# A change to a kernel

A Trainium2 kernel in Tile for eight cores. Each change is traced through the code before it is run; then its result is given, and at the end why.

## The inputs

From the reference program:

~~~python
kernel_name = 'mk_prb_d1_jaxref_r4_d07222'
~~~

The reference program's inputs, by name, type and shape, before any split over the cores:

~~~text
L0_attn_h_t: bfloat16 [8, 1024, 256]
L0_attn_W_DQ: bfloat16 [256, 32]
L0_attn_b_DQ: bfloat16 [32]
L0_attn_W_UQ: bfloat16 [32, 1024]
L0_attn_b_UQ: bfloat16 [1024]
L0_attn_W_DKV: bfloat16 [256, 32]
L0_attn_b_DKV: bfloat16 [32]
L0_attn_W_UK: bfloat16 [32, 1024]
L0_attn_b_UK: bfloat16 [1024]
L0_attn_W_UV: bfloat16 [32, 1024]
L0_attn_b_UV: bfloat16 [1024]
L0_attn_W_QR: bfloat16 [32, 256]
L0_attn_b_QR: bfloat16 [256]
L0_attn_W_KR: bfloat16 [256, 32]
L0_attn_b_KR: bfloat16 [32]
L0_attn_W_O: bfloat16 [1024, 256]
L0_attn_b_O: bfloat16 [256]
L0_ffn_g_info: bfloat16 [12, 2, 256]
L0_ffn_W_qkv: bfloat16 [256, 768]
L0_ffn_W_proj: bfloat16 [256, 256]
L0_ffn_b_proj: bfloat16 [256]
~~~

## The kernel

This version passes the check below. Parts that the changes do not touch are left out, as marked.

~~~python
import math
import concourse.bass as bass
import concourse.tile as tile
from concourse import mybir
from concourse.masks import make_identity
F32 = mybir.dt.float32
F16 = mybir.dt.float16
BF16 = mybir.dt.bfloat16
I32 = mybir.dt.int32
AF = mybir.ActivationFunctionType
ALU = mybir.AluOpType
AX = mybir.AxisListType
NT = 8
NH = 8
FH = 16
SCALE = 1.0 / math.sqrt(160.0)
EPS = 1e-5
EB = 20
SHIFT = 20.0
SLOT = 904.0
def input_shard_spec():
    return {"L0_attn_h_t": (("core_a", "core_b", "hbm"), None, None)}
def kernel(tc, ins, outs):
    nc = tc.nc
    I = lambda n: ins["L0_attn_" + n]
    J = lambda n: ins["L0_ffn_" + n]
    out = outs[0]
    import contextlib
    with contextlib.ExitStack() as st:
# ... lines 30 to 33 left out
        ps_m = st.enter_context(tc.psum_pool(name="ps_m", bufs=3))
        ps_a = st.enter_context(tc.psum_pool(name="ps_a", bufs=1))
        PE, ACT, DVE = mybir.EngineType.PE, mybir.EngineType.Activation, mybir.EngineType.DVE
        first = contextlib.ExitStack()
        first.enter_context(tc.manual_schedule(engines={PE, ACT}))
        def psm(shape, dt=F32):
            return ps_m.tile(shape, dt, tag="mx", name="mx")
        def psa(shape, dt=F32):
            return ps_a.tile(shape, dt, tag="acc", name="acc")
        x_sb = cp.tile([128, NT, 256], BF16, name="x_sb")
# ... lines 44 to 48 left out
        wqkv = cp.tile([128, 2, 768], BF16, name="wqkv")
        nc.sync.dma_start(out=wqkv[:], in_=J("W_qkv").rearrange("(k p) d -> p k d", p=128))
        eps_t = cp.tile([128, 1], F32, name="eps_t")
        nc.vector.memset(eps_t[:], EPS)
        warm = cp.tile([128, 1], F32, name="warm")
        nc.scalar.activation(out=warm[:], in_=eps_t[:], func=AF.Sqrt)
        wt0 = ep.tile([128, 2, 1024], BF16, tag="E", bufs=EB, name="wt0")
        wt1 = ep.tile([128, 2, 1024], BF16, tag="E", bufs=EB, name="wt1")
# ... lines 57 to 64 left out
        wcat = cp.tile([128, 2, 160], BF16, name="wcat")
        for i, n in enumerate(("W_DKV", "W_KR", "W_DKV", "W_KR", "W_DQ")):
            nc.sync.dma_start(out=wcat[:, :, 32 * i:32 * i + 32], in_=I(n).rearrange("(k p) d -> p k d", p=128))
        qg = cp.tile([128, 256], BF16, name="qg")
        nc.sync.dma_start(out=qg[:], in_=J("g_info")[0, 0:1, :].broadcast_to([128, 256]))
        bkv = cp.tile([128, 1], BF16, name="bkv")
        for i, n in enumerate(("b_DKV", "b_KR", "b_DKV", "b_KR")):
            nc.sync.dma_start(out=bkv[32 * i:32 * i + 32, :], in_=I(n).rearrange("(d o) -> d o", o=1))
        bdq = cp.tile([32, 1], BF16, name="bdq")
        nc.sync.dma_start(out=bdq[:], in_=I("b_DQ").rearrange("(d o) -> d o", o=1))
        bkvr = cp.tile([1, 32], BF16, name="bkvr")
        nc.sync.dma_start(out=bkvr[:], in_=I("b_DKV").rearrange("(o d) -> o d", o=1))
        wo = ep.tile([128, NH, 256], BF16, tag="E", bufs=EB, name="wo")
        nc.sync.dma_start(out=wo[:], in_=I("W_O").rearrange("(h p) d -> p h d", p=128))
        wpj = cp.tile([128, 2, 256], BF16, name="wpj")
        nc.sync.dma_start(out=wpj[:], in_=J("W_proj").rearrange("(k p) d -> p k d", p=128))
        brow = cp.tile([1, 2, 256], BF16, name="brow")
        nc.sync.dma_start(out=brow[:, 0, :], in_=I("b_O").rearrange("(o d) -> o d", o=1))
        nc.sync.dma_start(out=brow[:, 1, :], in_=J("b_proj").rearrange("(o d) -> o d", o=1))
        id16 = cp.tile([128, 128], F16, name="id16")
        make_identity(nc, id16[:])
        wqp = cp.tile([128, 2, 2, FH, 32], BF16, name="wqp")
        nc.gpsimd.memset(wqp[:].bitcast(F32), 0.0)
        idb = cp.tile([128, 128], BF16, name="idb")
        make_identity(nc, idb[:])
        id32 = cp.tile([128, 128], F32, name="id32")
        make_identity(nc, id32[:])
        ones = cp.tile([1, 128], F16, name="ones")
        nc.vector.memset(ones[:], 1.0)
        oneb = cp.tile([1, 128], BF16, name="oneb")
        nc.vector.memset(oneb[:], 1.0)
        mEO = cp.tile([128, 2], F32, name="mEO")
# ... lines 97 to 99 left out
        mv = cp.tile([128, NT, 2], F32, name="mv")
        std = cp.tile([128, NT], F32, name="std")
        rstd = cp.tile([128, NT], F32, name="rstd")
        nmr = cp.tile([128, NT], F32, name="nmr")
        xn = ep.tile([128, NT, 256], F16, tag="E", bufs=EB, name="xn")
        xnT = cp.tile([128, 2, 1024], F16, name="xnT")
        for n in range(NT):
            stt = wp.tile([128, 6], F32, tag="bn", bufs=4, name="bn")
            nc.vector.bn_stats(out=stt[:], in_=x_sb[:, n, :])
            nc.vector.bn_aggr(out=mv[:, n, :], in_=stt[:])
        c1 = cp.tile([128, 1], F32, name="c1")
# ... lines 111 to 113 left out
        cEO = cp.tile([128, 2], F32, name="cEO")
# ... lines 115 to 119 left out
        for n in (0, 1, 2, 3, 4, 5, 6, 7):
            eng = nc.vector if n in (0, 1, 2, 6) else nc.gpsimd
            eng.tensor_scalar(out=xn[:, n, :], in0=x_sb[:, n, :], scalar1=rstd[:, n:n + 1],
                              scalar2=nmr[:, n:n + 1], op0=ALU.mult, op1=ALU.add)
        def wq_pad(g, qk):
            nc.gpsimd.tensor_copy(
                out=wqp[:, qk, :, 4 * g:4 * g + 4, 0:16],
                in_=wqkv[:, :, qk * 256 + 64 * g:qk * 256 + 64 * g + 64].rearrange("p k (h d) -> p k h d", d=16))
        wq_pad(0, 1)
        wq_pad(0, 0)
        uqT = cp.tile([128, NH, 34], BF16, name="uqT")
        ukT = cp.tile([128, NH, 34], BF16, name="ukT")
        uvT = cp.tile([128, NH, 34], BF16, name="uvT")
        aw = cp.tile([33, NH, 64], F16, name="aw")
        nw = cp.tile([128, 2, 256], F16, name="nw")
        biasb = cp.tile([128, 256], F16, name="biasb")
        def f_wT(src, dst, r):
            p = psm([128, NH, 34], BF16)
            for h in range(NH):
                nc.tensor.transpose(out=p[:, h, 0:r], in_=src[0:r, h * 128:(h + 1) * 128], identity=idb[0:r, 0:r])
            nc.scalar.copy(out=dst[:, :, 0:r], in_=p[:, :, 0:r])
        def f_aw():
            p = psm([33, NH, 32])
            for h in range(NH):
                nc.tensor.matmul(out=p[:, h, :], lhsT=uqT[:, h, 0:33], rhs=ukT[:, h, 0:32], start=True, stop=True)
            nc.vector.tensor_scalar(out=aw[:, :, 0:32], in0=p[:], scalar1=SCALE, scalar2=None, op0=ALU.mult)
            nc.gpsimd.tensor_scalar(out=aw[:, :, 32:64], in0=wqr[0:33, 0:256].rearrange("p (h d) -> p h d", d=32),
                                    scalar1=SCALE, scalar2=0.0, op0=ALU.mult, op1=ALU.add)
        def f_nw(c):
            p = psm([128, 256])
            for j in range(4):
                h = 4 * c + j
                nc.tensor.matmul(out=p[32 * j:32 * j + 32, :], lhsT=uvT[:, h, 0:32], rhs=wo[:, h, :],
                                 start=True, stop=True)
            nc.vector.tensor_copy(out=nw[:, c, :], in_=p[:])
        def f_biasb():
            p = psm([128, 256])
            for h in range(NH):
                nc.tensor.matmul(out=p[:], lhsT=uvT[:, h, 32:33].broadcast_to([128, 128]), rhs=wo[:, h, :], start=(h == 0),
                                 stop=False)
            for i in range(2):
                nc.tensor.matmul(out=p[:], lhsT=oneb[:], rhs=brow[:, i, :], start=False, stop=(i == 1))
            nc.vector.tensor_copy(out=biasb[:], in_=p[:])
        def tr_quarter(u):
            pt = psm([128, 2, 256], F16)
            for j in range(2):
                for k in range(2):
                    nc.tensor.transpose(out=pt[:, k, j * 128:(j + 1) * 128],
                                        in_=xn[:, 2 * u + j, k * 128:(k + 1) * 128], identity=id16[:])
            nc.vector.tensor_copy(out=xnT[:, :, u * 256:(u + 1) * 256], in_=pt[:])
        qT = cp.tile([128, 4, 1024], F16, name="qT")
        kE = cp.tile([128, 4, 1024], F16, name="kE")
        kO = cp.tile([128, 4, 1024], F16, name="kO")
        def ffn_qk(g, qk, lo, w, act=False, dst=None, pool=psm, pm=False):
            sl = slice(lo, lo + w)
            q_, e_, o_ = dst or (qT[:, g, :], kE[:, g, :], kO[:, g, :])
            p = pool([128, 512])
            for k in range(2):
                nc.tensor.matmul(out=p[:, 0:w], lhsT=wqp[:, qk, k, 4 * g:4 * g + 4, :], rhs=xnT[:, k, sl],
                                 start=(k == 0), stop=(k == 1))
            if qk == 0:
                nc.vector.tensor_scalar(out=q_[:, sl], in0=p[:, 0:w], scalar1=c1[:], scalar2=None, op0=ALU.add)
            else:
                if pm:
                    kt = wp.tile([128, 256], F16, tag="kt", name="kt")
                    nc.vector.tensor_copy(out=kt[:], in_=p[:, 0:w])
                    for i, o in enumerate((e_, o_)):
                        nc.gpsimd.tensor_scalar(out=o[:, sl], in0=kt[:], scalar1=mEO[:, i:i + 1],
                                                scalar2=cEO[:, i:i + 1], op0=ALU.mult, op1=ALU.add)
                    return
                nc.vector.tensor_scalar(out=e_[:, sl], in0=p[:, 0:w], scalar1=mEO[:, 0:1], scalar2=cEO[:, 0:1],
                                        op0=ALU.mult, op1=ALU.add)
                if act:
                    nc.scalar.activation(out=o_[:, sl], in_=p[:, 0:w], func=AF.Identity, scale=mEO[:, 1:2],
                                         bias=cEO[:, 1:2])
                else:
                    nc.vector.tensor_scalar(out=o_[:, sl], in0=p[:, 0:w], scalar1=mEO[:, 1:2], scalar2=cEO[:, 1:2],
                                            op0=ALU.mult, op1=ALU.add)
        stage = {}
        def f_up(qk, u):
            if not stage:
                stage[0] = ep.tile([128, 2, 1024], F16, tag="E", bufs=EB, name="stage")
            p = psm([128, 256])
            for k in range(2):
                nc.tensor.matmul(out=p[:], lhsT=wqkv[:, k, qk * 256 + 128:qk * 256 + 256], rhs=xnT[:, k, u * 256:u * 256 + 256],
                                 start=(k == 0), stop=(k == 1))
            nc.vector.tensor_copy(out=stage[0][:, qk, u * 256:u * 256 + 256], in_=p[:])
        def f_fill(i):
            g = 2 + i % 2
            t, a = ((kE, cEO[:, 0:1]), (kO, cEO[:, 1:2]), (qT, c1[:]))[i // 2]
            nc.gpsimd.tensor_scalar(out=t[:, g, :], in0=wqp[:, 0].rearrange("p k h d -> p (k h d)"), scalar1=0.0, scalar2=a, op0=ALU.mult, op1=ALU.add)
        def f_sc(qk):
            for h in range(8):
                t = qT if qk == 0 else kO if h % 2 else kE
                j = 32 * (h % 4)
                nc.sync.dma_start(out=t[j:j + 16, 2 + h // 4, :], in_=stage[0][16 * h:16 * h + 16, qk, :])
        def quarter(u):
            tr_quarter(u)
            f_wT(wuq, uqT, 33)
            f_wT(wuk, ukT, 32)
            ffn_qk(0, 1, 256 * u, 256, act=(u == 0))
            ffn_qk(0, 0, 256 * u, 256)
            f_wT(wuv, uvT, 33)
        def ffn_block(chunks):
            return [("f", g, c, kp, eo) for g in range(4) for c in chunks for kp in range(4) for eo in range(2)]
        def mla_block(q0, nq):
            nk = 512 // nq
            return [("m", q0, nq, hp, k0, nk) for hp in range(4) for k0 in range(0, NT, nk)]
        seq = (ffn_block((0, 1)) + ffn_block((2,)) + mla_block(0, 256) + ffn_block((3,))[:16] + mla_block(256, 256) +
               ffn_block((3,))[16:] + mla_block(512, 256) + mla_block(768, 128) + mla_block(896, 128))
        E = {}
        S = {}
        def s_half(m):
            if m % 2 == 0:
                E[m // 2] = ep.tile([128, 2, 1024], BF16, tag="E", bufs=EB, name="E")
            et = E[m // 2]
            chain = seq[m][0] == "m" and seq[m][2] == 256 and seq[m][4] >= 4
            if not chain:
                S[m % 2] = ps_s.tile([128, 1024], F32, tag="s", name="s")
            sc = S[m % 2]
            if seq[m][0] == "f":
                _, g, c, kp, eo = seq[m]
                kk = kE if eo == 0 else kO
                v = sc[:].rearrange("p (j b q) -> p j b q", j=2, b=2)
                for b in range(2):
                    kb = 2 * kp + b
                    for j in range(2):
                        nc.tensor.matmul(out=v[:, j, b, :], lhsT=kk[64 * j:64 * j + 64, g, kb * 128:(kb + 1) * 128],
                                         rhs=qT[64 * j:64 * j + 64, g, c * 256:(c + 1) * 256], start=True, stop=True)
                nc.scalar.activation(out=et[:, m % 2, :], in_=sc[:], func=AF.Exp, scale=0.25)
            else:
                _, q0, nq, hp, k0, nk = seq[m]
                v = sc[:].rearrange("p (j b q) -> p j b q", j=2, b=nk)
                kk, ko = (kd, 512) if chain else (k2, 0)
                if not chain:
                    for j in range(2):
                        rs = slice(64 * j, 64 * j + 64)
                        nc.tensor.matmul(out=v[:, j, :, :], lhsT=oneK[rs, :],
                                         rhs=mq[rs, hp, None, q0 % 512:q0 % 512 + nq].broadcast_to([64, nk, nq]),
                                         start=True, stop=False, skip_group_check=True)
                for i in range(nk):
                    ks = slice((k0 + i) * 128 - ko, (k0 + i + 1) * 128 - ko)
                    for j in range(2):
                        rs = slice(64 * j, 64 * j + 64)
                        nc.tensor.matmul(out=v[:, j, i, :], lhsT=kk[rs, ks], rhs=q2[rs, hp, q0:q0 + nq],
                                         start=False, stop=True, skip_group_check=True)
                nc.scalar.activation(out=et[:, m % 2, :], in_=sc[:], func=AF.Exp)
        accs = {}
        zall = cp.tile([128, 16, 4, 2, 2], F32, name="zall")
        def av_ffn(m):
            _, g, c, kp, eo = seq[m]
            et = E[m // 2][:, eo, :].rearrange("p (j b q) -> p j b q", j=2, b=2)
            first = kp == 0 and eo == 0
            last = kp == 3 and eo == 1
            if first:
                accs["a"] = psa([128, 512])
            acc = accs["a"][:, 0:272].rearrange("p (h q s d) -> p h q s d", h=4, q=2, s=2)
            for b in range(2):
                kb = 2 * kp + b
                for j in range(2):
                    hd = 2 * j + eo
                    for qb in range(2):
                        nc.tensor.matmul(out=acc[:, hd, qb, :, :], lhsT=et[:, j, b, qb * 128:(qb + 1) * 128],
                                         rhs=va[:, kb, 4 * g + hd, :, :],
                                         start=(first and b == 0 and j == 0 and qb == 0),
                                         stop=(last and b == 1 and j == 1 and qb == 1), skip_group_check=True)
            if eo == 1:
                E.pop(m // 2)
            if last:
                return norm_ffn(g, c)
            return None
        def out_of_psum(w):
            f = wp.tile([128, 272], F32, tag="fa", bufs=3, name="fa")
            nc.vector.tensor_copy(out=f[:, 0:w], in_=accs["a"][:, 0:w])
            return f
        def norm_ffn(g, c):
            fs = out_of_psum(272)[:].rearrange("p (h q s d) -> p h q s d", h=4, q=2, s=2)
            z = zall[:, 4 * g + c, :, :, :]
            nc.gpsimd.tensor_copy(out=z, in_=fs[:, :, :, :, 16])
            zc = wp.tile([128, 4, 2, 2], F32, tag="zc", name="zc")
            nc.gpsimd.tensor_scalar(out=zc[:], in0=fs[:, :, :, :, 16], scalar1=1e-30, scalar2=0.0, op0=ALU.max, op1=ALU.add)
            def norm():
                zr = wp.tile([128, 4, 2, 2], F32, tag="zr", name="zr")
                nc.vector.reciprocal(out=zr[:], in_=zc[:])
                nc.gpsimd.tensor_tensor(out=zr[:], in0=zr[:],
                                        in1=selq[:, None, 2 * c:2 * c + 2, :].broadcast_to([128, 4, 2, 2]), op=ALU.mult)
                o1 = wp.tile([128, 4, 2, 2, 16], F32, tag="o1", name="o1")
                nc.gpsimd.tensor_tensor(out=o1[:], in0=fs[:, :, :, :, 0:16],
                                        in1=zr[:, :, :, :, None].broadcast_to([128, 4, 2, 2, 16]), op=ALU.mult)
                nc.gpsimd.tensor_tensor(
                    out=of[:, 2 * c:2 * c + 2, 64 * g:64 * g + 64].rearrange("p q (h d) -> p h q d", d=16),
                    in0=o1[:, :, :, 0, :], in1=o1[:, :, :, 1, :], op=ALU.add)
            return norm
        uns = {}
        def av_mla(m):
            _, q0, nq, hp, k0, nk = seq[m]
# ... lines 316 to 319 left out
            if hp == 0 and k0 == 0:
                uns[q0] = wp.tile([128, 2, 256], F16, tag="un", bufs=5, name="un")
# ... lines 322 to 331 left out
            if m % 2 == 1:
                E.pop(m // 2)
            if not last:
                return None
            hq = hp // 2
            eng = nc.gpsimd if m < 191 else nc.vector
            ft = out_of_psum(w)
            fs = ft[:, 0:w].rearrange("p (h q d) -> p h q d", h=4, q=nb)
            def norm():
                zr = wp.tile([128, 4, nb], F32, tag="zr2", name="zr2")
                nc.vector.reciprocal(out=zr[:], in_=fs[:, :, :, 32])
                eng.tensor_tensor(
                    out=uns[q0][:, 0:nb, 128 * hq:128 * hq + 128].rearrange("p q (h d) -> p h q d", d=32),
                    in0=fs[:, :, :, 0:32], in1=zr[:, :, :, None].broadcast_to([128, 4, nb, 32]), op=ALU.mult)
            return q0, nb, hq, norm
        def rsqrt(x, shape, tag, eng):
            y = cp.tile(shape, F32, name=tag + "y")
            t = cp.tile(shape, F32, name=tag + "t")
# ... lines 350 to 359 left out
        wg = cp.tile([128, 2, 48], F16, name="wg")
        ss = cp.tile([128, NT, FH], F32, name="ss")
        vraw = cp.tile([128, NT, 256], F16, name="vraw")
        bkvr16 = cp.tile([1, 48], F16, name="bkvr16")
        sims = cp.tile([128, 3, NT], F32, name="sims")
        vm = cp.tile([128, NT, 34], F16, name="vm")
        mall = cp.tile([128, 8, 2], F32, name="mall")
        selk = cp.tile([128, NT, 2], F32, name="selk")
        selq = cp.tile([128, NT, 2], F32, name="selq")
        unsel = cp.tile([128, NT, 2], F32, name="unsel")
        va = cp.tile([128, NT, FH, 2, 17], BF16, name="va")
        of = cp.tile([128, NT, 256], F16, name="of")
# ... lines 372 to 374 left out
        def f_wg0():
            qgf = wp.tile([128, 256], F32, tag="qgf", bufs=1, name="qgf")
            nc.gpsimd.tensor_tensor(out=qgf[:], in0=qg[:], in1=qg[:], op=ALU.mult)
            tmps.append(qgf)
            for k in range(2):
                tmp = wp.tile([128, 256], F32, tag="wgt", name="wgt")
                nc.gpsimd.tensor_tensor(out=tmp[:], in0=wqkv[:, k, 0:256], in1=qg[:], op=ALU.mult)
                tmps.append(tmp)
        def f_wg1():
            qss = wp.tile([128, FH], F32, tag="qss", bufs=1, name="qss")
            nc.vector.tensor_reduce(out=qss[:], in_=tmps[0][:].rearrange("p (h d) -> p h d", d=16), axis=AX.X, op=ALU.add)
            tmps.append(rsqrt(qss, [128, FH], "qg", nc.gpsimd))
            for k in range(2):
                nc.gpsimd.tensor_copy(out=wg[:, k, 16:48], in_=wcat[:, k, 0:32])
            nc.vector.memset(bkvr16[:], 0.0)
            nc.vector.tensor_copy(out=bkvr16[:, 16:48], in_=bkvr[:])
        def f_wg2():
            for k in range(2):
                tmr = wp.tile([128, FH], F32, tag="wgr", name="wgr")
                nc.vector.tensor_reduce(out=tmr[:], in_=tmps[1 + k][:].rearrange("p (h d) -> p h d", d=16), axis=AX.X, op=ALU.add)
                nc.vector.tensor_tensor(out=wg[:, k, 0:16], in0=tmr[:], in1=tmps[3][:], op=ALU.mult)
        def f_sim(n):
# ... lines 397 to 408 left out
            qv = wp.tile([128, 256], F16, tag="qv", bufs=3, name="qv")
            nc.vector.tensor_copy(out=qv[:], in_=p[:])
            sqs[n] = wp.tile([128, 256], F32, tag="sq", bufs=6, name="sq")
            nc.gpsimd.tensor_tensor(out=sqs[n][:], in0=qv[:], in1=qv[:], op=ALU.mult)
        def f_simr(n):
            nc.vector.tensor_reduce(out=ss[:, n, :], in_=sqs[n][:].rearrange("p (h d) -> p h d", d=16), axis=AX.X,
                                    op=ALU.add)
        def f_v(n):
            p = psm([128, 256])
            for k in range(2):
                nc.tensor.matmul(out=p[:], lhsT=xnT[:, k, n * 128:(n + 1) * 128], rhs=wqkv[:, k, 512:768],
                                 start=(k == 0), stop=(k == 1))
            nc.vector.tensor_copy(out=vraw[:, n, :], in_=p[:])
        rns = []
        def f_simq():
            rns.append(rsqrt(ss, [128, NT, FH], "rn", nc.gpsimd))
        def f_simx():
            pd = pdt[0]
            cs = cp.tile([128, NT, FH], F32, name="cs")
# ... lines 428 to 432 left out
            mm = cp.tile([128, 2], F32, name="mm")
# ... lines 434 to 439 left out
        mg = cp.tile([128, 2], F32, name="mg")
        m22 = cp.tile([2, 2], F32, name="m22")
        ones32 = cp.tile([2, 128], F32, name="ones32")
        mp = {}
        def f_mask0():
            nc.vector.tensor_reduce(out=mg[:], in_=mall[:].rearrange("p r f -> p f r"), axis=AX.X, op=ALU.max)
        def f_mask1():
            pt = psm([2, 128])
            nc.tensor.transpose(out=pt[:], in_=mg[:], identity=id32[:])
            m2 = cp.tile([2, 1], F32, name="m2")
            nc.vector.tensor_reduce(out=m2[:], in_=pt[:], axis=AX.X, op=ALU.max)
            nc.vector.tensor_scalar(out=m22[:], in0=id32[0:2, 0:2], scalar1=m2[:], scalar2=None, op0=ALU.mult)
        def f_mask2():
            pt = psm([128, 2])
            nc.tensor.matmul(out=pt[:], lhsT=ones32[:], rhs=m22[:], start=True, stop=True)
            ma = cp.tile([128, 2], F32, name="ma")
            nc.vector.tensor_copy(out=ma[:], in_=pt[:])
            thr = cp.tile([128, 1], F32, name="thr")
# ... lines 458 to 465 left out
            for n in range(NT):
                nc.gpsimd.tensor_copy(out=va[:, n, :, :, 16], in_=selk[:, n, None, :].broadcast_to([128, FH, 2]))
                for s in range(2):
                    eng = nc.vector if (s == 0 and (n < 2 or n % 2 == 0)) or (s == 1 and n < 1) else nc.gpsimd
                    eng.tensor_scalar(out=va[:, n, :, s, 0:16],
                                      in0=vraw[:, n, :].rearrange("p (h d) -> p h d", d=16),
                                      scalar1=selk[:, n, s:s + 1], scalar2=0.0, op0=ALU.mult, op1=ALU.add)
            nc.vector.tensor_scalar(out=unsel[:], in0=selq[:], scalar1=0.25, scalar2=None, op0=ALU.is_lt)
        k2 = cp.tile([128, 1024], F16, name="k2")
        kd = cp.tile([128, 512], F16, name="kd")
        oneK = cp.tile([128, 128], F16, name="oneK")
        mq = cp.tile([128, 4, 512], F16, name="mq")
        cq = cp.tile([33, 1024], F16, name="cq")
        q2 = cp.tile([128, 4, 1024], F16, name="q2")
        def f_memsets():
            nc.gpsimd.memset(ones32[:], 1.0)
            nc.gpsimd.memset(cq[32:33, :], 1.0)
            nc.gpsimd.memset(oneK[:].bitcast(F32), 0.0)
            for j in range(2):
                nc.gpsimd.memset(oneK[64 * j:64 * j + 1, :], 1.0)
            for i in range(4):
                nc.gpsimd.memset(mq[:, i, :].bitcast(F32), 0.0)
            nc.gpsimd.memset(vm[:, :, 32:34], 1.0)
        def f_k(u):
            sl = slice(u * 256, (u + 1) * 256)
            p = psm([128, 256])
            for k in range(2):
                nc.tensor.matmul(out=p[:], lhsT=wcat[:, k, 0:128], rhs=xnT[:, k, sl], start=(k == 0), stop=(k == 1))
            nc.vector.tensor_scalar(out=k2[:, sl], in0=p[:], scalar1=bkv[:], scalar2=None, op0=ALU.add)
            if u >= 2:
                so = slice((u - 2) * 256, (u - 1) * 256)
                nc.vector.scalar_tensor_tensor(out=kd[:, so], in0=p[:], scalar=bkv[:], in1=k2[:, so], op0=ALU.add,
                                               op1=ALU.subtract)
        def f_c(u):
            sl = slice(u * 256, (u + 1) * 256)
            p = psm([32, 256])
            for k in range(2):
                nc.tensor.matmul(out=p[:], lhsT=wcat[:, k, 128:160], rhs=xnT[:, k, sl], start=(k == 0), stop=(k == 1))
            nc.vector.tensor_scalar(out=cq[0:32, sl], in0=p[:], scalar1=bdq[:], scalar2=None, op0=ALU.add)
        def f_q(hp, c):
            sl = slice(c * 256, (c + 1) * 256)
            p = psm([128, 256])
            nc.tensor.matmul(out=p[:], lhsT=aw[:, 2 * hp:2 * hp + 2, :], rhs=cq[:, sl], start=True, stop=True)
            nc.vector.tensor_copy(out=q2[:, hp, sl], in_=p[:])
        nmT = cp.tile([NH, 512], F16, name="nmT")
        nmq = {}
        def f_max(qb, hp, t):
            if qb not in nmq:
                nmq[qb] = wp.tile([128, NH, 2], F32, tag="nm2", name="nm2")
            nm2 = nmq[qb]
            qs, ts = slice(qb * 128, qb * 128 + 128), slice(t * 512, (t + 1) * 512)
            ps = {}
            for j in range(2):
                ps[j] = psm([128, 512])
                rs = slice(64 * j, 64 * j + 64)
                nc.tensor.matmul(out=ps[j][:], lhsT=q2[rs, hp, qs], rhs=k2[rs, ts], start=True, stop=True)
            for j in range(2):
                nc.vector.tensor_reduce(out=nm2[:, 2 * hp + j, t:t + 1], in_=ps[j][:], axis=AX.X, op=ALU.max, negate=True)
        nms = {}
        def f_nm(qb):
            nms[qb] = wp.tile([128, NH], F16, tag="nm", name="nm")
            with nc.allow_low_precision(reason="softmax shift rounded to fp16"):
                nc.vector.tensor_reduce(out=nms[qb][:], in_=nmq[qb][:], axis=AX.X, op=ALU.min)
        def f_maxT(qb):
            pt = psm([NH, 128], F16)
            nc.tensor.transpose(out=pt[:], in_=nms[qb][:], identity=id16[:])
            nc.vector.tensor_copy(out=nmT[:, qb % 4 * 128:qb % 4 * 128 + 128], in_=pt[:])
        def f_maxD(c):
            dl = slice(c % 2 * 256, c % 2 * 256 + 256)
            for hp in range(4):
                for j in range(2):
                    nc.sync.dma_start(out=mq[64 * j:64 * j + 1, hp, dl], in_=nmT[2 * hp + j:2 * hp + j + 1, dl])
        flag = cp.tile([1, 1], I32, name="flag")
        gd = {}
        def f_guard1():
            g1 = ep.tile([128, 4, 256], F32, tag="E", bufs=EB, name="g1")
# ... lines 542 to 551 left out
            ok = cp.tile([128, 1], F32, name="ok")
            nc.vector.tensor_reduce(out=ok[:], in_=a, axis=AX.X, op=ALU.min)
            gd["ok"] = ok
        def f_guard2():
            pt = psm([1, 128])
            nc.tensor.transpose(out=pt[:], in_=gd["ok"][:], identity=id32[:])
            mn = cp.tile([1, 1], F32, name="mn")
            nc.vector.tensor_reduce(out=mn[:], in_=pt[:], axis=AX.X, op=ALU.min)
            nc.vector.tensor_scalar(out=flag[:], in0=mn[:], scalar1=0.5, scalar2=None, op0=ALU.is_lt)
        def f_guard3():
            bad = nc.values_load(flag[0:1, 0:1], engines=(mybir.EngineType.PE, mybir.EngineType.Activation,
                                                          mybir.EngineType.DVE))
            with tc.If(bad > 0, preferred_fallthrough_block=False):
                pA, pB = psm([128, 512]), psm([128, 512])
                mb = ep.tile([128, 2, 1024], BF16, tag="E", bufs=EB, name="mb")
                sm = ep.tile([128, 1024], F32, tag="E", bufs=EB, name="fsm")
                ee = ep.tile([128, 2, 1024], F16, tag="E", bufs=EB, name="fe")
                w = wp.tile([128, 128], F32, tag="fbw", bufs=1, name="fbw")
                sc = wp.tile([128, 4], F32, tag="fsc", bufs=1, name="fsc")
                o0 = wp.tile([128, 16], F32, tag="fo0", bufs=1, name="fo0")
# ... lines 572 to 577 left out
                for g in range(4):
                    for j in range(4):
                        rs = slice(64 * (j // 2), 64 * (j // 2) + 64)
                        kk = kO if j % 2 else kE
                        h = 4 * g + j
                        for n in range(NT):
                            for s in range(2):
# ... lines 585 to 604 left out
                                if s == 0:
                                    nc.vector.tensor_scalar(out=o0[:], in0=pB[:, 0:16], scalar1=sc[:, 3:4], scalar2=None,
                                                            op0=ALU.mult)
                                else:
                                    nc.vector.scalar_tensor_tensor(out=of[:, n, 16 * h:16 * h + 16], in0=pB[:, 0:16],
                                                                   scalar=sc[:, 3:4], in1=o0[:], op0=ALU.mult, op1=ALU.add)
        parts = {}
        ots = {}
        uts = {}
        def f_ofT(n):
            pt = psm([128, 2, 128], F16)
            for k in range(2):
                nc.tensor.transpose(out=pt[:, k, :], in_=of[:, n, k * 128:(k + 1) * 128], identity=id16[:])
            ots[n] = wp.tile([128, 2, 128], F16, tag="ot", bufs=3, name="ot")
            nc.vector.tensor_copy(out=ots[n][:], in_=pt[:])
        def f_unT(q0, qb, k):
            pt = psm([128, 128], F16)
            nc.tensor.transpose(out=pt[:], in_=uns[q0][:, qb, k * 128:(k + 1) * 128], identity=id16[:])
            uts[q0 // 128 + qb, k] = wp.tile([128, 128], F16, tag="ut", bufs=6, name="ut")
            nc.vector.tensor_copy(out=uts[q0 // 128 + qb, k][:], in_=pt[:])
        def mm_ffn(p, n):
            for k in range(2):
                nc.tensor.matmul(out=p[:], lhsT=ots[n][:, k, :], rhs=wpj[:, k, :], start=(k == 0),
                                 stop=(k == 1))
        def mm_mla(p, n):
            for k in range(2):
                nc.tensor.matmul(out=p[:], lhsT=uts[n, k][:], rhs=nw[:, k, :], start=(k == 0),
                                 stop=(k == 1))
        def f_xb(i):
            parts[i] = ep.tile([128, 4, 256], F32, tag="E", bufs=EB, name="part")
            nc.gpsimd.tensor_tensor(out=parts[i][:], in0=x_sb[:, 4 * i:4 * i + 4, :],
                                    in1=biasb[:, None, :].broadcast_to([128, 4, 256]), op=ALU.add)
        def f_part(n):
            p = psm([128, 256])
            (mm_mla if n < 4 else mm_ffn)(p, n)
            nc.vector.tensor_tensor(out=parts[n // 4][:, n % 4, :], in0=p[:], in1=parts[n // 4][:, n % 4, :], op=ALU.add)
        def f_out(n):
            p = psm([128, 256])
            (mm_ffn if n < 4 else mm_mla)(p, n)
            res = wp.tile([128, 256], BF16, tag="res", bufs=3, name="res")
            nc.vector.tensor_tensor(out=res[:], in0=p[:], in1=parts[n // 4][:, n % 4, :], op=ALU.add)
            rv = ep.tile([128, 8, 256], BF16, tag="E", bufs=EB, name="rv")
            with tc.collective(replica_groups=[list(range(8))], shared_outs=[rv[:]], sems=1) as cc:
                (recv,) = cc.sems
                cc.remote_dma_broadcast_einops(rv[:], res[:], remote_sem=recv, repeat="R p f -> S p R f")
                cc.wait_inc(recv, 16, acquire=[rv[:]])
            nc.sync.dma_start(out=out.rearrange("r (p n) d -> p r n d", n=NT)[:, :, n, :], in_=rv[:])
        class Job:
            def __init__(self, slot, dl, pe, banks, dve, f, mode=128, tol=120, key=None, after=(), gap=1, pool=0):
                self.slot, self.dl, self.pe, self.banks, self.dve, self.f, self.mode, self.tol = (
                    slot, dl, pe, banks, dve, f, mode, tol)
                self.key, self.after, self.gap, self.pool = key, after, gap, pool
            def ready(self, m):
                return (self.slot <= m and all(k in done and done[k] + self.gap <= m for k in self.after)
                        and all(avail.get(k, 0) < M["pe"] + 300 for k in self.after))
        jobs = []
        done = {}
        avail = {}
        def add(*a, **k):
            jobs.append(Job(*a, **k))
        M = dict(pe=0.0, dve=0.0, mode=64, exp=[-904.0, -904.0], bank=[0.0] * 3, acc=0.0, pool=3000.0, av=0, patience=0)
        def switch(mode):
            if M["mode"] != mode:
                M["pe"] += 109
                M["mode"] = mode
        def dve_ops(t, costs):
            for c in costs:
                M["dve"] = max(M["dve"], t + 190) + c
            return M["dve"]
        def fits(j, limit):
            t = M["pe"]
            if j.banks:
                t = max(t, sorted(M["bank"])[j.banks - 1] + 140)
                if t - M["pe"] > M["patience"]:
                    return False
            sw = 0 if M["mode"] == j.mode or not j.pe else 109 * (2 if j.mode == 128 else 1)
            return t + sw + j.pe <= limit + j.tol
        def run(j):
            if j.pe:
                switch(j.mode)
            if j.banks:
                M["pe"] = max(M["pe"], sorted(M["bank"])[j.banks - 1] + 140)
            M["pe"] += j.pe
            j.f()
            done[j.key] = M["m"]
            end = dve_ops(M["pe"], j.dve)
            if j.pool:
                M["pool"] = max(M["pool"], end) + j.pool
                avail[j.key] = M["pool"] + 150
            if j.banks:
                bk = sorted(M["bank"])
                for i in range(j.banks):
                    bk[i] = end if j.banks == 1 else end - 600 * (j.banks - 1 - i)
                M["bank"] = bk
        QM, LAG, BATCH = 64, 6, 2
        first_slot = {0: 96, 1: 128, 2: 160, 3: 176}
        for u in range(1, 4):
            add(2 * u - 2, 2 * u, 260, 1, [330], lambda u=u: tr_quarter(u))
            add(2 * u - 2, 2 * u, 280, 1, [330, 330], lambda u=u: ffn_qk(0, 1, 256 * u, 256))
        add(2, 7, 280, 1, [330], lambda: ffn_qk(0, 0, 256, 256))
        for n in range(NT):
            add(4, 20, 380, 1, [330], lambda n=n: f_sim(n), tol=250, key=("sim", n), after=["wg"], pool=625)
            add(5 + n, 99, 0, 0, [335], lambda n=n: f_simr(n), key=("simr", n), after=[("sim", n)], gap=1)
        add(0, 99, 0, 0, [160, 160], f_simq, key="simq", after=[("simr", n) for n in range(NT)], gap=0, pool=3500)
        add(0, 99, 0, 0, [200, 200, 70, 70, 70, 100, 330], f_simx, key="simx", after=["simq"], gap=1)
        add(4, 99, 0, 0, [], lambda: [wq_pad(1, qk) for qk in (1, 0)])
        add(0, 2, 0, 0, [335, 130, 130, 60, 60], f_wg1, key="wg1", pool=1900)
        add(2, 9, 0, 0, [335, 335, 80, 80], f_wg2, key="wg", after=["wg1"])
        for i in range(6):
            add(13 + i, 0, 0, 0, [], lambda i=i: f_fill(i), key=("fill", i), after=["wg1"], pool=1085)
        add(12, 99, 0, 0, [], f_memsets)
        for u in range(4):
            add(9 + u, 16 + 2 * u - 1, 280, 1, [330, 330], lambda u=u: ffn_qk(1, 1, 256 * u, 256))
        add(8, 15, 280, 1, [330], lambda: ffn_qk(1, 0, 0, 256))
        add(12, 23, 280, 1, [330], lambda: ffn_qk(1, 0, 256, 256))
        for qk in (1, 0):
            for u in range(4):
                add(8, 27, 280, 1, [330], lambda qk=qk, u=u: f_up(qk, u), key=("up", qk, u))
            add(8, 29, 0, 0, [], lambda qk=qk: f_sc(qk), key=("sc", qk), after=[("up", qk, u) for u in range(4)] + [("fill", i) for i in range(6)])
        for n in range(NT):
            add(10 + n, 22 + n, 280, 1, [330], lambda n=n: f_v(n), tol=200, key=("v", n))
        MK = 16
        add(MK, 99, 0, 0, [85], f_mask0, key="m0", after=["simx"], gap=5)
        add(MK + 1, 32, 60, 1, [200, 130], f_mask1, key="m1", after=["m0"])
        add(MK + 2, 34, 60, 1, [70, 130, 200, 80, 80, 18, 18, 196, 196, 196, 196, 196, 80], f_mask2, key="m2", after=["m1"] + [("v", n) for n in range(NT)], pool=5000)
        add(20, 34, 150, 1, [330], f_aw, key="aw")
        add(46, 90, 300, 1, [330], lambda: f_nw(0), tol=200, key="nw0")
        add(47, 90, 300, 1, [330], lambda: f_nw(1), tol=200, key="nw1")
        add(48, 94, 1310, 1, [330], f_biasb, tol=700, key="biasb")
        for u in range(4):
            add(16 + u, 40, 280, 1, [330, 330], lambda u=u: f_k(u), key=("k", u))
        for u in range(4):
            add((18, 40, 62, 80)[u], (40, 60, 82, 100)[u], 280, 1, [330], lambda u=u: f_c(u), key=("c", u))
        fq0 = {0: 22, 1: 50, 2: 72, 3: 90}
        for c in range(4):
            for hp in range(4):
                add(fq0[c] + hp, fq0[c] + 20, 150, 1, [330], lambda hp=hp, c=c: f_q(hp, c), key=("q", hp, c),
                    mode=QM, after=["aw", ("c", c)])
        for g in range(2):
            add(46 + 3 * g, 62 + 8 * g, 280, 1, [330], lambda g=g: ffn_qk(g, 0, 512, 256))
            add(80 + g, (111, 119)[g], 280, 1, [330], lambda g=g: ffn_qk(g, 0, 768, 256))
        add(99, 0, 0, 0, [], lambda: f_xb(0), key="xb0", after=["biasb"])
        add(140, 0, 0, 0, [], lambda: f_xb(1), key="xb1")
        maxes = [(qb, hp, t) for qb in range(NT) for hp in range(4) for t in range(2)]
        def first_av(a):
            return seq[a][3] == 0 and seq[a][4] == 0 if seq[a][0] == "f" else seq[a][3] % 2 == 0 and seq[a][4] == 0
        def s_cost(m):
            return 262 if m > 191 or seq[m][0] == "f" or seq[m][2] == 256 and seq[m][4] >= 4 else 524
        def run_av(m):
            a = M["av"]
            M["av"] += 1
            switch(128)
            if seq[a][0] == "f":
                _, g, c, kp, eo = seq[a]
                if first_av(a):
                    M["pe"] = max(M["pe"], M["acc"] + 140)
                M["pe"] += 205
                last = av_ffn(a)
                if last:
                    M["acc"] = dve_ops(M["pe"], [348])
                    M["pool"] = max(M["pool"], M["acc"]) + 350
                    avail["fs", a], done["fs", a] = M["pool"] + 150, m
                    add(m + 1, 0, 0, 0, [169], last, key=("rec", a), after=[("fs", a)], pool=1250)
                    if g == 3 and c == 3:
                        add(m + 2, 0, 0, 0, [270] * 4 + [200] * 3 + [335], f_guard1, key="g1", after=[("rec", a)])
                        add(m + 5, 0, 60, 1, [198, 69], f_guard2, key="g2", after=["g1"], gap=3)
                        add(m + 7, 0, 0, 0, [], f_guard3, key="g3", after=["g2"], gap=2)
                        for n in range(NT):
                            add(m + 8 + n, 0, 90, 1, [198], lambda n=n: f_ofT(n), key=("oT", n), after=["g3"])
                            add(m + 9 + n, 0, 270, 1, [335],
                                (lambda n=n: f_out(n)) if n < 4 else (lambda n=n: f_part(n)),
                                key=("end" if n < 4 else "part", n),
                                after=[("oT", n), "xb1"] + ([("part", n)] if n < 4 else []))
                return last
            if first_av(a):
                M["pe"] = max(M["pe"], M["acc"] + 140)
            M["pe"] += 205
            fin = av_mla(a)
            if fin:
                M["acc"] = dve_ops(M["pe"], [348])
                avail["fs", a], done["fs", a] = M["acc"] + 150, m
                q0, nb, hq, norm = fin
                add(m + 1, 0, 0, 0, [110] if a < 191 else [110, 335], norm, key=("rec", a), after=[("fs", a)],
                    pool=625 * (a < 191))
                for qb in range(nb):
                    n = q0 // 128 + qb
                    add(m + 1, 0, 50, 1, [140], lambda q0=q0, qb=qb, hq=hq: f_unT(q0, qb, hq), key=("uT", n, hq), after=[("rec", a)])
                    if hq == 1:
                        add(m + 2, 0, 270, 1, [335],
                            (lambda n=n: f_part(n)) if n < 4 else (lambda n=n: f_out(n)),
                            key=("part" if n < 4 else "end", n),
                            after=[("uT", n, 0), ("uT", n, 1), "xb0"]
                            + ([] if n < 4 else [("part", n)]))
            return fin is not None
        def filler():
            if M["av"] < 192 and not first_av(M["av"]) and "a" in accs and M["mode"] == 128:
                nc.tensor.matmul(out=accs["a"][:, 272:400], lhsT=kE[:, 0, 0:128], rhs=qT[:, 0, 0:128], start=False, stop=False,
                                 skip_group_check=True)
                M["pe"] += 66
        quarter(0)
        f_wg0()
        first.close()
        st.enter_context(tc.manual_schedule(engines={PE, ACT, DVE}))
        for m in range(192):
            M["m"] = m
            while "m2" in done and m - M["av"] > 2 * (EB - 2 - ("biasb" not in done) - (m >= 96) - (m >= 136) - 3 * (m > 160)):
                run_av(m)
            while True:
                late = [j for j in jobs if j.dl and j.dl <= m]
                if not late:
                    break
                j = next((j for j in late if all(k in done and avail.get(k, 0) < M["pe"] + 300 for k in j.after)), None)
                if j is None:
                    break
                jobs.remove(j)
                run(j)
            switch(64)
            M["pe"] = max(M["pe"], M["exp"][-2] + 140) + s_cost(m)
            if seq[m][0] == "m":
                assert ("mD", seq[m][1] // 256) in done
                assert all(("q", hp, seq[m][1] // 256) in done for hp in range(4))
            s_half(m)
            M["exp"].append(max(M["exp"][-1], M["pe"] + 190) + SLOT)
            ncost = s_cost(m + 1)
            limit = max(M["exp"][-1] - 190, M["exp"][-2] + 140 + ncost) - ncost
            eff = 0
            def try_job(js, tol):
                for j in js:
                    if j.pe == 0 or fits(j, limit + tol):
                        jobs.remove(j)
                        run(j)
                        return 600 if j.pe else 1
                return 0
            def av_time():
                a = M["av"]
                if avail.get("m2", 1e9) > M["pe"] or a > m - 2 or a > 191:
                    return None
                return max(M["pe"], M["acc"] + 140) if first_av(a) else M["pe"]
            def try_av():
                t = av_time()
                if t is None or t - M["pe"] > M["patience"]:
                    return 0
                if t + 205 + (109 if M["mode"] == 128 else 218) > limit + 40:
                    return 0
                run_av(m)
                return 1
            def try_max(ahead):
                if not maxes or m < 24:
                    return 0
                qb, hp, t = maxes[0]
                c = qb // 2
                if ("q", hp, c) not in done or ("k", 3) not in done:
                    return 0
                left = len(maxes) - 16 * (3 - c)
                forced = m + left + 7 >= first_slot[c]
                behind = 64 - len(maxes) < aim(m)
                if not forced and not (behind or ahead and M["dve"] < limit):
                    return 0
                if forced and took[0] >= 1:
                    return 0
                job = Job(0, 0, 270, 2, [598, 598], lambda: f_max(qb, hp, t), mode=64)
                if not forced and (M["dve"] > limit + 1200 or not fits(job, limit + (100 if behind else 0))):
                    return 0
                took[0] += 1
                maxes.pop(0)
                run(job)
                if hp == 3 and t == 1:
                    add(m + 1, first_slot[c] - 5, 0, 0, [85], lambda qb=qb: f_nm(qb), key=("nm", qb))
                    add(m + 2, first_slot[c] - 4, 60, 1, [67], lambda qb=qb: f_maxT(qb), key=("mT", qb),
                        after=[("nm", qb)])
                    if qb % 2 == 1:
                        add({2: 113, 3: 145}.get(c, 0), first_slot[c] - 3, 0, 0, [], lambda c=c: f_maxD(c),
                            key=("mD", c), after=[("mT", qb - 1), ("mT", qb)])
                return 512
            def aim(m):
                pts = ((0, 0), (34, 0), (158, 64), (999, 64))
                for (a, u), (e, v) in zip(pts, pts[1:]):
                    if a <= m < e:
                        return u + (v - u) * (m - a) / (e - a)
            took = [0]
            def ready_jobs():
                r = [j for j in jobs if j.ready(m)]
                r.sort(key=lambda j: (not (j.key and j.key[0] in ("sim", "simr")), j.dl or 0, j.slot))
                return r
            while try_job([j for j in ready_jobs() if j.pe == 0], 0):
                pass
            M["patience"] = 60
            free = limit - M["pe"]
            r = ready_jobs()
            hot = [j for j in r if j.key in ("m1", "m2") or j.dl and j.dl <= m + 2 or m - j.slot > 14]
            navs = m - 1 - M["av"] if av_time() is not None else 0
            if (M["mode"] == 128 or hot or navs >= BATCH or not navs) and (free >= 218 + 410 or hot or not navs):
                while True:
                    r = ready_jobs()
                    hot = [j for j in r if j.pe == 0 or j.key in ("m1", "m2") or j.dl and j.dl <= m + 2 or m - j.slot > 14]
                    x = try_job(hot, 150)
                    if not x and m - M["av"] > LAG:
                        x = try_av()
                    x = x or try_job(r, 0) or try_av()
                    if not x and M["mode"] == 128:
                        M["patience"] = 400
                        x = try_av() or try_job(ready_jobs(), 0)
                    if not x:
                        break
                    eff += x
            M["patience"] = 60
            while True:
                x = try_max(False) or try_max(True)
                if not x:
                    M["patience"] = 2000
                    x = try_max(False)
                if not x:
                    break
                eff += x
            while try_job([j for j in ready_jobs() if j.pe == 0], 0):
                pass
            if eff < 500 and "a" in accs:
                filler()
        M["m"] = 1000
        while M["av"] < 192 or jobs:
            if M["av"] < 192:
                run_av(192)
            while True:
                M["m"] += 10
                j = next((j for j in jobs if j.ready(M["m"])), None)
                if j is None:
                    M["pe"] += 100 * (M["av"] == 192)
                    break
                jobs.remove(j)
                run(j)
        print("MODEL", *[round(x) for x in M["exp"][2:]])
~~~

## The check

Each version is built for the chip and then run in the instruction-level simulator with its race detector on. The run must end, and the outputs must be finite and agree with the reference within bounds. A version can fail by a data race, a semaphore race, a deadlock, NaN or inf, wrong values, a read of memory that it has not written, or a refusal by the build. The simulator fills memory that was never written with NaN and refuses most reads of bytes that still belong to an earlier tile. Tile gives a tile its slot at its first write; tiles of one tag take their slots in the order in which the code first writes them, while other ready work may be reordered; a deadlock over slots is found when the kernel is built.

## Change 1, to the kernel above

~~~diff
--- before.py
+++ after.py
@@ -226,7 +226,7 @@
             nk = 512 // nq
             return [("m", q0, nq, hp, k0, nk) for hp in range(4) for k0 in range(0, NT, nk)]
         seq = (ffn_block((0, 1)) + ffn_block((2,)) + mla_block(0, 256) + ffn_block((3,))[:16] + mla_block(256, 256) +
-               ffn_block((3,))[16:] + mla_block(512, 256) + mla_block(768, 128) + mla_block(896, 128))
+               ffn_block((3,))[16:] + mla_block(512, 256) + mla_block(768, 256))
         E = {}
         S = {}
         def s_half(m):
@@ -696,7 +696,7 @@
                 for i in range(j.banks):
                     bk[i] = end if j.banks == 1 else end - 600 * (j.banks - 1 - i)
                 M["bank"] = bk
-        QM, LAG, BATCH = 64, 6, 2
+        QM, LAG, BATCH, LATE, OVER = 64, 6, 4, 20, 40
         first_slot = {0: 96, 1: 128, 2: 160, 3: 176}
         for u in range(1, 4):
             add(2 * u - 2, 2 * u, 260, 1, [330], lambda u=u: tr_quarter(u))
@@ -768,7 +768,7 @@
                     if g == 3 and c == 3:
                         add(m + 2, 0, 0, 0, [270] * 4 + [200] * 3 + [335], f_guard1, key="g1", after=[("rec", a)])
                         add(m + 5, 0, 60, 1, [198, 69], f_guard2, key="g2", after=["g1"], gap=3)
-                        add(m + 7, 0, 0, 0, [], f_guard3, key="g3", after=["g2"], gap=2)
+                        add(m + 7, 0, 0, 0, [], f_guard3, key="g3", after=["g2", ("mD", 3)], gap=3)
                         for n in range(NT):
                             add(m + 8 + n, 0, 90, 1, [198], lambda n=n: f_ofT(n), key=("oT", n), after=["g3"])
                             add(m + 9 + n, 0, 270, 1, [335],
@@ -844,7 +844,7 @@
                 t = av_time()
                 if t is None or t - M["pe"] > M["patience"]:
                     return 0
-                if t + 205 + (109 if M["mode"] == 128 else 218) > limit + 40:
+                if t + 205 + (109 if M["mode"] == 128 else 218) > limit + OVER:
                     return 0
                 run_av(m)
                 return 1
@@ -893,7 +893,7 @@
             r = ready_jobs()
             hot = [j for j in r if j.key in ("m1", "m2") or j.dl and j.dl <= m + 2 or m - j.slot > 14]
             navs = m - 1 - M["av"] if av_time() is not None else 0
-            if (M["mode"] == 128 or hot or navs >= BATCH or not navs) and (free >= 218 + 410 or hot or not navs):
+            if (M["mode"] == 128 or hot or navs >= BATCH or not navs) and (free >= 218 + 410 or m - M["av"] > LATE and free >= 218 + 160 or hot or not navs):
                 while True:
                     r = ready_jobs()
                     hot = [j for j in r if j.pe == 0 or j.key in ("m1", "m2") or j.dl and j.dl <= m + 2 or m - j.slot > 14]
~~~

### Trace

1. Hunks in order.
   - `seq`: the two 128-wide MLA blocks at 768 and 896 become `mla_block(768, 256)`. It touches the `s` PSUM tiles, `mq`, `q2`, `kd`, and tags `un`, `fa`, `ut`.
   - `BATCH` goes from 2 to 4; `LATE=20` and `OVER=40` are new names.
   - `g3` additionally waits for `("mD", 3)`, with gap 3.
   - `limit + 40` becomes `limit + OVER`.
   - The gate on the 128-mode phase gains one alternative using `LATE`.

2. Length of `seq`. FFN gives 64 + 32 = 96, then MLA 96..111, FFN 112..127, MLA 128..143, FFN 144..159, MLA 160..175. The old tail had nk=4, so 4×2 entries twice, 16 in all. The new one has nk=2, so 4×4 = 16, at 176..191. The total stays 192, so `range(192)`, `m < 191` and `first_slot[3] = 176` still match.

3. Does the chain form work at 176? Trips: m=176 (hp 0, k0=0) allocates `S[0]`; 177 (k0=2) allocates `S[1]`; 178 (k0=4) satisfies `seq[m][2] == 256 and seq[m][4] >= 4` and reuses `S[0]`; 179 reuses `S[1]`. At 178, `ks` is 512-512 = 0..127 for i=0, and `kd[:, 0:256]` holds k(512..767) minus k(0..255). `S[0]` holds the scores of k tiles 0 and 1, so the sum is right. The last pair 190/191 uses k0=4/6 on tiles first written at 188/189.

4. PSUM bits. `v[:, j, :, :]` is 2×256 fp32 = 512 columns, exactly one bank per j, so the two row halves write different banks. The `oneK` matmul with `start=True` sets every column's bit. The later `start=False` matmuls add, as the Trainium skill's PSUM page states for set bits. ACT's exp read between them is a synchronized mid-group read, which that page allows; Tile supplies the waits.

5. Are `mq` and `q2` filled for 768..1023? `q0 % 512` = 256, slice 256:512. `f_maxD(3)` writes `dl` = 256:512 from `nmT` for qb 6 and 7. The asserts ask for `768 // 256 = 3` and all `("q", hp, 3)`. `q` has deadline 110, and `mD` has deadline 173 after the forced maxima. Both come before 176.

6. AV side. With nb=2, w = 272 fits `fa`'s 272 columns, as in earlier blocks. Part of `av_mla` is left out and is not judged. `un` tiles drop from five to four against bufs=5. At a=191 `eng` is the vector engine, whose operands are SBUF tiles.

7. Can `ut` (bufs=6) block? Order: (4,0),(5,0),(4,1),(5,1),(6,0),(7,0),(6,1),(7,1). The seventh, after `rec` 191, needs (4,0) read by `f_out(4)`, which needs `("part", 4)`, hence `g3`. av(159) is forced by the lag bound 2·(20-2-0-1-1-3) = 26 at about m=186. In the tail the inner loop steps `M["m"]` by 10 and drains ready jobs between AVs, while 32 AVs remain after 159. `end` 4 and 5 are therefore issued ahead of `rec` 191's transposes.

8. Does the new `g3` dependency ever stay unmet? The key is `("mD", c)` with c=3, added when qb=7 finishes, and the assert at 176 forces it done. `done + 3` is at most about 176, so `g3` only moves later. Every consumer waits on `"g3"`, so nothing overtakes it.

9. Does reordering exhaust another tag? `fa` has 3 buffers; its fourth copy sits on DVE before a late `norm` only if `rec` lags three groups. A group is 8 AVs, and `rec` costs no PE time, so it runs as soon as its `avail` allows. Pool load per FFN group is 350+1250 ns against at least 1640 ns of AV time, so it keeps up. The E bound `2 * (EB - 2 - ...)` is unchanged and caps live pairs however BATCH delays AVs.

10. `ot` has 3 buffers. Could `f_ofT(3)` be issued ahead of `f_out(0)`? In the main loop the 90 ns transpose fits more easily than the 270 ns job. Yet `end(n)` sorts before `oT(n+1)` at equal slot, and chained slots now cost 262 instead of 524, giving more room. In the tail, list order alternates oT, end. A full run of the model cannot be done by hand, so a slot cycle here stays a small risk.

11. Before m2 is done, `av_time()` returns None, `navs` is 0 and the gate is open through `not navs`. The early schedule is untouched. `OVER` equals the old 40.

12. Weighing: no wrong index, shape or bank is found. The riskiest new access is the chained accumulate at 178, closed by the `S[m % 2]` reuse and the matching `kd` slice. What remains is a slot-order deadlock from the altered schedule. The forecast is that it passes.

Verdict before the run: it passes the check (chance of passing: 77 in 100).

### Result

The version deadlocked.

~~~text
concourse.bass_interp.DeadlockException: Deadlock detected!
Tile ot_11144 (needed by I-11145, InstTensorCopy from kernel.py::619) is waiting for a slot of tag 'ot' (without tag= or offset=, a tile's tag is its name) of pool 'work' (bufs=3); all of that tag's slots are held by ot_11103, ot_11108, ot_11139.
Tile mx_11221 (needed by I-11222, InstMatmult from kernel.py::622) is waiting for a slot of tag 'mx' (without tag= or offset=, a tile's tag is its name) of pool 'ps_m' (bufs=3); all of that tag's slots are held by mx_11141, mx_11184, mx_11217.
If the tiles on a line above must be live at the same time, raise bufs= for their tag or give some of them another tag.
Core 0, ins I-11188, InstTensorTensor from kernel.py::645 deadlocked waiting for instruction I-11145, InstTensorCopy from kernel.py::619 to start in instruction I-11188
Core 0, ins I-11192, InstRemoteDMABroadcastHostgenTriggerAnt from kernel.py::649 deadlocked waiting for instruction I-11188, InstTensorTensor from kernel.py::645 to complete in instruction I-11192
Core 0, ins I-11193, InstRemoteWaitInc from kernel.py::650 deadlocked waiting for instruction I-11192, InstRemoteDMABroadcastHostgenTriggerAnt from kernel.py::649 to complete in instruction I-11193
Core 0, ins I-11194, InstDMACopy from kernel.py::651 deadlocked waiting for instruction I-11193, InstRemoteWaitInc from kernel.py::650 to complete in instruction I-11194
Core 0, ins I-11220, InstTensorCopy from kernel.py::624 deadlocked waiting for instruction I-11188, InstTensorTensor from kernel.py::645 to start in instruction I-11220
Core 0, ins I-11224, InstTensorCopy from kernel.py::624 deadlocked waiting for instruction I-11222, InstMatmult from kernel.py::622 to complete in instruction I-11224
Core 0, ins I-11224, InstTensorCopy from kernel.py::624 deadlocked waiting for instruction I-11220, InstTensorCopy from kernel.py::624 to start in instruction I-11224
[cut]
~~~

## Trying a fix

`ot_11144`, needed by I-11145 in `f_ofT`, finds all three `ot` slots held; the `f_out` add I-11188 stands behind it on DVE, and `mx_11221` then waits for a bank. Likely five `f_ofT` calls precede `f_out(0)`: its matmuls free the first tile, while `f_out(1)` lies behind I-11222. The message is cut. The new `("mD", 3)` and `gap=3` hold `g3` until several `oT` slots have passed. All are then ready in one `m`; `gap=1` keeps each consumer out of it. Step 10 missed that. The repair here ties `oT(n)` to the consumer of `n - 3`; more buffers would only move the limit, and earlier `g3` would drop the intended wait. `ut` has six buffers, so transposes (6,1) and (7,1) need the same tie to `("end", n - 2)`.

~~~diff
--- before.py
+++ after.py
@@ -771,5 +771,6 @@
                         add(m + 7, 0, 0, 0, [], f_guard3, key="g3", after=["g2", ("mD", 3)], gap=3)
                         for n in range(NT):
-                            add(m + 8 + n, 0, 90, 1, [198], lambda n=n: f_ofT(n), key=("oT", n), after=["g3"])
+                            add(m + 8 + n, 0, 90, 1, [198], lambda n=n: f_ofT(n), key=("oT", n),
+                                after=["g3"] + ([("end" if n < 7 else "part", n - 3)] if n > 2 else []))
                             add(m + 9 + n, 0, 270, 1, [335],
                                 (lambda n=n: f_out(n)) if n < 4 else (lambda n=n: f_part(n)),
@@ -789,5 +790,6 @@
                 for qb in range(nb):
                     n = q0 // 128 + qb
-                    add(m + 1, 0, 50, 1, [140], lambda q0=q0, qb=qb, hq=hq: f_unT(q0, qb, hq), key=("uT", n, hq), after=[("rec", a)])
+                    add(m + 1, 0, 50, 1, [140], lambda q0=q0, qb=qb, hq=hq: f_unT(q0, qb, hq), key=("uT", n, hq),
+                        after=[("rec", a)] + ([("end", n - 2)] if hq == 1 and n > 5 else []))
                     if hq == 1:
                         add(m + 2, 0, 270, 1, [335],
~~~

By induction every consumer up to `n - 3` is issued before `oT(n)`, so at most three `ot` tiles are live when its copy is reached. The new edges form no cycle: `end` 0 to 3 need parts finished from earlier blocks, and `end` 4 and 5 never need the gated transposes. Jobs shift later, so the order around the `E` slots and `fa` changes; a second slot wait hidden by this one is the main risk, and a modest one. Chance of passing: 80 in 100.

The patched version passed the check.

The run confirms that the two new edges together pass the check; neither was tested alone, and the patched version was not run on a chip. By the code the `oT` edge is the one that bears on the reported `ot` wait. "By induction every consumer up to `n - 3` is issued before `oT(n)`" does not follow from the edges alone: `oT(4)` waits for `end` 1, and nothing among the edges puts `end` 0 before `end` 1. That every consumer up to `n - 3` comes first also needs the jobs to be taken in slot and list order, which they are when they are ready together and cost the same. "more buffers would only move the limit" is too strong: only eight `ot` tiles are ever made, so `bufs=8` would end the wait for this tag if the memory is there. The `oT` edge gives up some freedom to issue transposes ahead of `end` or `part`. "(6,1) and (7,1) need the same tie" is not shown: no run shows a `ut` wait. "until several `oT` slots have passed" is also unproven: gap 3 on `g2` alone accounts for one slot.

## Why change 1 failed

The rule comes from the message and the code: under `manual_schedule(engines={PE, ACT, DVE})` each of those engines keeps the written order, and a tile needing a slot waits until an older tile of its tag is released. The waiting instruction here is a copy on DVE, while the readers that release an `ot` tile are matmuls on PE. Such a matmul may be written later and still run, as long as PE is not held up itself. Here PE is held up: `mx_11221` needs a PSUM bank, and of the three that are held, `mx_11141` is read by the waiting copy, and the other two by I-11188 and I-11220, which stand behind it on DVE. The matmuls that would release the `ot` tiles are written after that point. The kernel before the change had the same `bufs=3` and no consumer edge; only its modelled timing spaced the jobs.

On a chip. The build stops while the instructions are being ordered, so no program exists and nothing reaches a chip.

The trace in hindsight. Step 10 raised the right question and closed it wrongly: "`end(n)` sorts before `oT(n+1)` at equal slot". Sorting applies only to ready jobs, and before the patch nothing in the printed `add` calls limited `oT` to three ahead. `fits` also accepts the 90 ns job more readily than the 270 ns one.

Step 8 took "`g3` only moves later" as harmless. It also reckoned `done + 3` for `mD` alone, though the gap holds for `g2` too. With `g2` at its earliest, `m + 5`, `g3` moves from `m + 7` to `m + 8`, so `oT` 0 and `oT` 1 both first become ready at `m + 9`. How much the edge on `mD` or the altered AV pace added is not shown. Its "Every consumer waits on `"g3"`" says nothing of order among `oT` and `end`.

Step 7's point on `ut` was met by no message, but the tail's draining of ready jobs, used in steps 7 and 10, does not cover the main loop. Which m the burst fell in is not shown. The patched version makes `oT` n wait for the consumer of n - 3, so the spacing no longer rests on modelled time alone; the order among the consumers still comes from the job list.

To carry over. When a change delays a job that gates several queued producers, check whether their consumers can be issued as early. If program order is fixed and the tag has only `bufs` slots, look for an explicit edge from the consumer of an old tile to the later producer, or for enough slots for all the tiles, not for spacing by timing. Where the consumer runs on another engine, ask whether that engine can reach it while the producer waits.
